# Transformer blocks with cross-attention and several mixture-of-experts layers on batched tokens

A Trainium2 kernel in raw Bass, and a series of changes to it. Each change is traced through the code, then its result is given.

The kernel runs in three phases: a loop of four trips over batch pairs, a loop over 64 experts with a ring of four buffers, and a second loop of four trips that finishes the outputs. In the first and third phases two slots, each with four PSUM banks, advance together: `run_pair` alternates their program segments at every `yield` on tensor, vector and scalar. Sync and gpsimd move data, with gpsimd scattering token numbers into `token_d` and gathering rows for the experts and the results. Semaphores wrapped in `Signal` order producers and consumers inside a trip, and at its end `iteration_end` and `release()` bring the engines together and clear the range of loop semaphores. The expert loop and the scatter and gather counts use semaphores outside that range, most with targets that grow with the trip number, while `idx_ready` and `rows_used` are cleared after each wait on gpsimd.

## The inputs

The reference program's inputs, by name, type and shape:

~~~text
x: float32 [8, 112, 256]
ctx_512: float32 [8, 375, 128]
L0_xattn_Wq: float32 [256, 256]
L0_xattn_bq: float32 [256]
L0_xattn_Wk: float32 [128, 256]
L0_xattn_bk: float32 [256]
L0_xattn_Wv: float32 [128, 256]
L0_xattn_bv: float32 [256]
L0_xattn_Wo: float32 [256, 256]
L0_xattn_bo: float32 [256]
L0_ffn_Wg: float32 [8, 256, 256]
L0_ffn_Wu: float32 [8, 256, 256]
L0_ffn_Wd: float32 [8, 256, 256]
L0_ffn_Wr: float32 [256, 8]
L0_ffn_temperature: float32 [1]
L1_xattn_ln1_g: float32 [256]
L1_xattn_ln1_b: float32 [256]
L1_xattn_ln2_g: float32 [256]
L1_xattn_ln2_b: float32 [256]
L1_xattn_a1_wq: float32 [16, 256, 32]
L1_xattn_a1_wk: float32 [16, 256, 32]
L1_xattn_a1_wv: float32 [16, 256, 32]
L1_xattn_a1_li1_w: float32 [512, 256]
L1_xattn_a1_li1_b: float32 [256]
L1_xattn_a1_lnx_g: float32 [256]
L1_xattn_a1_lnx_b: float32 [256]
L1_xattn_a1_lny_g: float32 [256]
L1_xattn_a1_lny_b: float32 [256]
L1_xattn_a1_ln3_g: float32 [256]
L1_xattn_a1_ln3_b: float32 [256]
L1_xattn_a1_li2_w: float32 [256, 1024]
L1_xattn_a1_li2_b: float32 [1024]
L1_xattn_a1_li3_w: float32 [1024, 256]
L1_xattn_a1_li3_b: float32 [256]
L1_xattn_a2_wq: float32 [16, 256, 32]
L1_xattn_a2_wk: float32 [16, 128, 32]
L1_xattn_a2_wv: float32 [16, 128, 32]
L1_xattn_a2_li1_w: float32 [512, 256]
L1_xattn_a2_li1_b: float32 [256]
L1_xattn_a2_lnx_g: float32 [256]
L1_xattn_a2_lnx_b: float32 [256]
L1_xattn_a2_lny_g: float32 [128]
L1_xattn_a2_lny_b: float32 [128]
L1_xattn_a2_ln3_g: float32 [256]
L1_xattn_a2_ln3_b: float32 [256]
L1_xattn_a2_li2_w: float32 [256, 1024]
L1_xattn_a2_li2_b: float32 [1024]
L1_xattn_a2_li3_w: float32 [1024, 256]
L1_xattn_a2_li3_b: float32 [256]
L1_ffn_router_w: float32 [64, 256]
L1_ffn_w_gate: float32 [64, 256, 192]
L1_ffn_w_up: float32 [64, 256, 192]
L1_ffn_w_down: float32 [64, 192, 256]
L1_ffn_ws_gate_up: float32 [256, 384]
L1_ffn_ws_down: float32 [192, 256]
L2_xattn_Wq: float32 [256, 256]
L2_xattn_Wkv: float32 [512, 128]
L2_xattn_Wo: float32 [256, 256]
L2_ffn_centroids: float32 [16, 256]
L2_ffn_expert_biases: float32 [16]
L2_ffn_Wr: float32 [16, 256, 256]
L2_ffn_br: float32 [16, 256]
L2_ffn_Ws: float32 [2, 256, 256]
L2_ffn_bs: float32 [2, 256]
L3_xattn_Wq: float32 [256, 256]
L3_xattn_bq: float32 [256]
L3_xattn_Wk: float32 [128, 256]
L3_xattn_bk: float32 [256]
L3_xattn_Wv: float32 [128, 256]
L3_xattn_bv: float32 [256]
L3_ffn_w_gate: int32 [768, 256]
L3_ffn_w_up: int32 [768, 256]
L3_ffn_w_down: int32 [256, 768]
~~~

## The kernel

This version passes the check below. Parts that the changes do not touch are left out, as marked.

~~~python
from contextlib import ExitStack
import concourse.bass as bass
from concourse import mybir
ALU = mybir.AluOpType
ACT = mybir.ActivationFunctionType
F32 = mybir.dt.float32
I32 = mybir.dt.int32
U32 = mybir.dt.uint32
AX_X = mybir.AxisListType.X
NB, TQ, DM = 8, 112, 256
TK, DC, KP = 375, 128, 125
KJ = TK // KP
NT = NB * TQ
NH = 16
E0, E1, E2 = 8, 64, 16
TOP1 = 8
F1 = 192
FH = F1 // 2
CAP = 128
NSLOT = E1 * CAP
DROPPED = float(1 << 20)
RING = 4
EPS = 1e-5
MAGIC = float(0x5f3759df - (1 << 22) - (1 << 31))
CENTER = 0.36787944117144233
LOWER, UPPER = 0.21231792754821915, 0.5
# ... lines 27 to 32 left out
WA, WA_N = layout([("q0", 512), ("k0", 256), ("v0", 256), ("o0", 512), ("r0", 16)]
# ... lines 34 to 37 left out
WC, WC_N = layout([("q3", 512), ("k3", 256), ("v3", 256), ("o3", 512), ("c2", 32)]
                  + [(f"p{e}", 1024) for e in range(E2 // 2)]
                  + [("ws", 1024), ("br", 256), ("q4", 512), ("k4", 256), ("v4", 256)])
WI_N = 3 * 1536
RING_N = 1280
RA, RA_N = layout([(n, DM) for n in ("bv0", "bo0", "ln1g", "ln1b", "ln2g", "ln2b", "o1b", "g1b", "o2b", "g2b")])
RC, RC_N = layout([(n, DM) for n in ("bs0", "bs1", "bv4")] + [("ebias", DM)])
CO, CO_N = layout([("bq0", 2), ("bk0", 2), ("x1g", 2), ("x1b", 2), ("y1g", 2), ("y1b", 2), ("n1g", 2), ("n1b", 2),
                   ("f1b", 8), ("x2g", 2), ("x2b", 2), ("y2g", 1), ("y2b", 1), ("n2g", 2), ("n2b", 2), ("f2b", 8),
                   ("bq4", 2), ("bk4", 2), ("even", 1), ("odd", 1), ("temp", 1)])
CS, CS_N = layout([("ident", 128), ("before", 128), ("after", 128), ("iota", E1)])
class Signal:
    def __init__(self, sem, step=1):
        self.sem, self.step = sem, step
        self.restart()
    def restart(self):
        self.sent, self.seen = 0, {}
    def by(self, ins):
        self.sent += 1
        ins.then_inc(self.sem, self.step)
    def wait(self, eng, n=1):
        self.skip(eng, n)
        eng.wait_ge(self.sem, self.seen[eng.engine] * self.step)
    def skip(self, eng, n=1):
        self.seen[eng.engine] = self.seen.get(eng.engine, 0) + n
CHANNELS = [
    "ctx_sums", "ctxT_ready", "z_ready", "xn_ready", "xnT_sums", "xnT_ready",
    "proj_v_sums", "proj_v_done", "proj_s_sums", "proj_s_done",
    "score_sums", "nmax_ready", "probs_ready", "probsT_sums", "probsT_ready", "av_sums",
    "o_ready", "oT_sums", "oT_ready", "out_sums",
    "gu_sums", "tanh_ready", "h_ready", "down_sums", "acc_done",
    "f1_sums", "gelu_ready", "f2_sums",
    "logit_sums", "logits_ready", "exp_ready", "mask_ready", "pos_sums", "slots_ready",
    "gate_ready", "gateT_sums", "gateT_ready", "pair_sums", "pair_done", "x_ready",
]
DMA_CHANNELS = ["loaded", "stored"]
def build(nc, T):
    x_d = T["x"].rearrange("b t d -> (b t) d")
    ctx_d = T["ctx"].rearrange("b (j p) d -> b p j d", p=KP)
    out_d = T["out"].rearrange("b t d -> (b t) d")
    with ExitStack() as ctx:
        def sb(name, shape, dt=F32):
            return ctx.enter_context(nc.sbuf_tensor(name, shape, dt))
        def sem(name):
            return ctx.enter_context(nc.semaphore(name))
        def dram(name, shape, dt=F32):
            return nc.dram_tensor(name, shape, dt, kind="Internal").ap()
# ... lines 85 to 90 left out
        W = sb("W", [128, WA_N + RA_N])
# ... lines 92 to 96 left out
        def w(name, a=None, table=WA):
            at, n = table[name]
            v = W[:, at:at + n]
            return v if a is None else v.rearrange("p (a b) -> p a b", a=a)
        def wc(name, a=None):
            return w(name, a, WC)
        def row(name, p=TQ, table=RA, base=WA_N):
            at, n = table[name]
            return W[0:p, base + at:base + at + n]
# ... lines 106 to 110 left out
        B0 = TOK0 + E1
        def work(n):
            nonlocal B0
            B0 += n
            assert B0 <= WA_N + RA_N
            return W[:, B0 - n:B0]
        ewg = [W[:, RING0 + r * RING_N:RING0 + r * RING_N + 768].rearrange("p (c n) -> p c n", c=2) for r in range(RING)]
        ewd = [W[0:FH, RING0 + r * RING_N + 768:RING0 + (r + 1) * RING_N].rearrange("p (c n) -> p c n", c=2) for r in range(RING)]
        expert_tokens = W[:, TOK0:TOK0 + E1].bitcast(U32)
        xg = [work(DM) for r in range(RING)]
        xidx = [work(1).bitcast(U32) for r in range(RING)]
        ey = [work(DM) for r in range(RING)]
        eT = [work(2 * CAP).rearrange("p (c t) -> p c t", c=2) for r in range(2)]
        eth, eh = [[work(2 * CAP)[0:FH].rearrange("p (c t) -> p c t", c=2) for r in range(2)] for _ in range(2)]
        ea = [work(2 * CAP)[0:FH].rearrange("p (c t) -> p c t", c=2) for r in range(2)]
        w3 = [W[:, FLT0 + 1536 * n:FLT0 + 1536 * (n + 1)] for n in range(3)]
        def col(name, c=0, p=128):
            at = CO[name][0] + c
            return cols[0:p, at:at + 1]
        def const(name):
            at, n = CS[name]
            return consts[:, at:at + n]
        ident = const("ident")
        banks = [ctx.enter_context(nc.psum_tensor(f"bank{n}", [128, 512], F32)) for n in range(8)]
        class Slot:
            pass
        slots = []
        first_sem = None
        for s in range(2):
            S = Slot()
            slots.append(S)
            S.s = s
            S.A, S.B, S.O, S.T = [banks[4 * s + n] for n in range(4)]
            f = lambda n, shape, dt=F32: sb(f"{n}_{s}", shape, dt)
            S.x, S.xn, S.x1, S.xo = f("x", [TQ, DM]), f("xn", [TQ, DM]), f("x1", [TQ, DM]), f("xo", [TQ, DM])
            S.xnT, S.ynT = f("xnT", [128, 2, TQ]), f("ynT", [128, 2, TQ])
            S.oc = f("oc", [128, 512])
            S.ctx = S.oc[0:KP, 0:KJ * DC].rearrange("p (j d) -> p j d", j=KJ)
# ... lines 149 to 167 left out
            S.i8 = f("i8", [TQ, 8], U32)
            S.slotf, S.idf, S.w8 = f("slotf", [TQ, 8]), f("idf", [TQ, 8]), f("w8", [TQ, 8])
            S.scat, S.slot = f("scat", [TQ, 8], U32), f("slotu", [TQ, 8], U32)
            S.tok = f("tok", [TQ, 1], U32)
            S.sc = f("sc", [TQ, 8])
            S.gT = f("gT", [E2, TQ])
        def K_self(S):
            return S.kv[:, 0:4 * TQ].rearrange("p (c t) -> p c t", c=4)
        loop_sems = []
        for S in slots:
            for n in CHANNELS + DMA_CHANNELS:
                g = Signal(sem(f"{n}_{S.s}"), 16 if n in DMA_CHANNELS else 1)
                loop_sems.append(g)
                S.__dict__[n] = g
        vstep = Signal(sem("vector_step"))
        sstep = Signal(sem("scalar_step"))
        arrived = Signal(sem("arrived"))
        loop_sems += [vstep, sstep, arrived]
        lo, hi = min(g.sem.num for g in loop_sems), max(g.sem.num for g in loop_sems)
        assert hi - lo + 1 == len(loop_sems)
        go = {e.engine: sem(f"go{n}") for n, e in enumerate((nc.sync, nc.tensor, nc.vector, nc.scalar))}
        const_in, vconst, ztab_in = sem("const_in"), sem("vconst"), sem("ztab_in")
        w_in = {n: sem(f"w_in_{n}") for n in ("attn0", "ffn0", "attn1", "attn2", "route1")}
        wc_in, wi_in, w3_ready = sem("wc_in"), sem("wi_in"), sem("w3_ready")
        for S in slots:
            S.scattered, S.gathered = sem(f"scattered_{S.s}"), sem(f"gathered_{S.s}")
        rtemp_ready = sem("rtemp_ready")
        slots_in = sem("slots_in")
        idx_ready = sem("idx_ready")
        ew_in = [sem(f"expert_w_in{r}") for r in range(RING)]
        xg_in = [sem(f"rows_in{r}") for r in range(RING)]
        rows_used = [sem(f"rows_used{r}") for r in range(RING)]
# ... lines 200 to 203 left out
        def restart():
            for g in loop_sems:
                g.restart()
        def iteration_end(eng):
            eng.drain().then_inc(arrived.sem, 1)
            eng.wait_ge(go[eng.engine], 1)
            eng.sem_clear(go[eng.engine])
        def run_pair(program, *args):
            live = [program(S, *args) for S in slots]
            while live:
                for g in list(live):
                    if next(g, live) is live:
                        live.remove(g)
        block = ctx.enter_context(nc.Block())
        @block.sync
        def _(sp):
            sp.dma_start(cols[:], T["cols"]).then_inc(const_in, 16)
            sp.dma_start(consts[:], T["consts"]).then_inc(const_in, 16)
            restart()
            with sp.Fori(0, NB // 2) as i:
                for S in slots:
                    S.loaded.by(sp.dma_start(S.x[:], x_d[bass.ds(i * 2 * TQ + S.s * TQ, TQ), :]))
                    S.loaded.by(sp.dma_start(S.ctx, ctx_d[bass.ds(i * 2 + S.s, 1)].rearrange("o p j d -> (o p) j d")))
                    S.loaded.by(sp.dma_start(S.tok[:], T["tokens"][bass.ds(i * 2 * TQ + S.s * TQ, TQ), :]))
                for S in slots:
                    rows = bass.ds(i * 2 * TQ + S.s * TQ, TQ)
                    S.slots_ready.wait(sp)
                    S.stored.by(sp.dma_start(xn1_d[rows, :], S.xn[:]))
                    S.stored.by(sp.dma_start(slot_d[rows, :], S.slot[:]))
                    S.stored.by(sp.dma_start(gate_d[rows, :], S.w8[:]))
                for S in slots:
                    rows = bass.ds(i * 2 * TQ + S.s * TQ, TQ)
                    S.x_ready.wait(sp)
                    sp.wait_ge(S.scattered, i * 16 * TOP1 + 16 * TOP1)
                    S.stored.by(sp.dma_start(xmid_d[rows, :], S.x[:]))
                for S in slots:
                    S.stored.wait(sp, 4)
                iteration_end(sp)
            def expert_weights(r, e):
                one = not isinstance(e, int)
                for dst, src in ((ewg[r], T["eg"]), (ewd[r], T["ed"])):
                    src = src[bass.ds(e, 1)].rearrange("o p n -> (o p) n") if one else src[e]
                    sp.dma_start(dst.rearrange("p c n -> p (c n)"), src).then_inc(ew_in[r], 16)
            def store_y(r, i):
                sp.wait_ge(ey_ready, i * RING + r + 1)
                y3 = y_d.rearrange("(p e) d -> p e d", e=E1)
                e = i * RING + r
                dst = y3[:, e, :] if isinstance(i, int) else y3[:, bass.ds(e, 1), :].rearrange("p o d -> p (o d)")
                sp.dma_start(dst, ey[r]).then_inc(y_out[r], 16)
            for r in range(RING):
                expert_weights(r, r)
            sp.dma_start(W[:, 0:WC_N], T["wc"]).then_inc(wc_in, 16)
            sp.dma_start(W[:, INT0:INT0 + WI_N].bitcast(I32), T["wi"]).then_inc(wi_in, 16)
            sp.dma_start(W[:, RC0:RC0 + RC_N], T["rc"].partition_broadcast(128)).then_inc(wc_in, 16)
            with sp.Fori(0, E1 // RING - 1) as i:
                for r in range(RING):
                    sp.wait_ge(ey_sums, i * RING + r + 1)
                    expert_weights(r, i * RING + RING + r)
                    store_y(r, i)
            for r in range(RING):
                store_y(r, E1 // RING - 1)
            restart()
            with sp.Fori(0, NB // 2) as i:
                for S in slots:
                    rows = bass.ds(i * 2 * TQ + S.s * TQ, TQ)
                    S.loaded.by(sp.dma_start(S.slot[:], slot_d[rows, :]))
                    S.loaded.by(sp.dma_start(S.w8[:], gate_d[rows, :]))
                    S.loaded.by(sp.dma_start(S.x[:], xmid_d[rows, :]))
                    S.loaded.by(sp.dma_start(S.ctx, ctx_d[bass.ds(i * 2 + S.s, 1)].rearrange("o p j d -> (o p) j d")))
                for S in slots:
                    S.x_ready.wait(sp)
                    S.stored.by(sp.dma_start(out_d[bass.ds(i * 2 * TQ + S.s * TQ, TQ), :], S.x[:]))
                for S in slots:
                    S.stored.wait(sp)
                iteration_end(sp)
        @block.gpsimd
        def _(pool):
            def release():
                pool.drain()
                pool.wait_ge(arrived.sem, 4)
                pool.sem_clear(range(lo, hi + 1))
                for g in go.values():
                    pool.sem_inc(g, 1)
            zero = slots[0].P[:, 0, 0:NSLOT // 128].bitcast(U32)
            pool.memset(zero, 0).then_inc(vconst, 1)
            pool.memset(ones[:], 1.0).then_inc(vconst, 1)
            pool.wait_ge(vconst, 1)
            pool.dma_start(token_d.rearrange("(p c) o -> p (c o)", p=128), zero).then_inc(ztab_in, 16)
            pool.wait_ge(ztab_in, 16)
            pool.memset(taken[:], 0.0).then_inc(vconst, 1)
            restart()
            with pool.Fori(0, NB // 2) as i:
                for S in slots:
                    S.loaded.wait(pool, 3)
                    S.slots_ready.wait(pool)
                    for k in range(TOP1):
                        pool.indirect_dma_start(
                            token_d, bass.IndirectOffsetOnAxis(ap=S.scat[:, k:k + 1], axis=0), S.tok[:], None,
                            bounds_check=NSLOT - 1, oob_is_err=False).then_inc(S.scattered, 16)
                release()
            pool.dma_start(expert_tokens, token_d.rearrange("(p e) o -> p (e o)", e=E1)).then_inc(slots_in, 16)
            pool.wait_ge(slots_in, 16)
            def gather(r, at):
                pool.indirect_dma_start(xg[r], None, xn1_d, bass.IndirectOffsetOnAxis(ap=at, axis=0)).then_inc(xg_in[r], 16)
            for r in range(RING):
                gather(r, expert_tokens[:, r:r + 1])
            with pool.Fori(0, E1 // RING - 1) as i:
                for r in range(RING):
                    pool.tensor_copy(xidx[r], W[:, bass.ds(i * RING + (TOK0 + RING + r), 1)].bitcast(U32)).then_inc(idx_ready, 1)
                    pool.wait_ge(idx_ready, 1)
                    pool.sem_clear(idx_ready)
                    pool.wait_ge(rows_used[r], 1)
                    pool.sem_clear(rows_used[r])
                    gather(r, xidx[r])
            for r in range(RING):
                pool.wait_ge(y_out[r], 16 * (E1 // RING))
            restart()
            with pool.Fori(0, NB // 2) as i:
                for S in slots:
                    S.loaded.wait(pool, 4)
                    for k in range(TOP1):
                        pool.indirect_dma_start(
                            S.y8[:, k, :], None, y_d, bass.IndirectOffsetOnAxis(ap=S.slot[:, k:k + 1], axis=0)
                        ).then_inc(S.gathered, 16)
                release()
        @block.tensor
        def _(pe):
            def mm(out, pairs, close=True):
                last = None
                for n, (l, r) in enumerate(pairs):
                    last = nc.tensor.matmul(out, l, r, start=n == 0, stop=n == len(pairs) - 1)
                return last
            def transpose_x(S):
                S.xn_ready.wait(pe)
                for c in range(2):
                    last = nc.tensor.transpose(S.T[:, c * TQ:(c + 1) * TQ], S.xn[:, c * 128:(c + 1) * 128], ident[0:TQ, 0:TQ])
                S.xnT_sums.by(last)
# ... lines 341 to 354 left out
            def attention(S, D, wq, wk, wv, wo, context, keys):
# ... lines 356 to 389 left out
                yield
                def score(h):
                    c, g, par = (h // 8, (h % 8) // 2, h % 2) if D == 16 else (h // 4, h % 4, 0)
                    lanes = slice(32 * g, 32 * g + 32)
                    bank = [S.A, S.B][h % 2]
                    S.score_sums.by(nc.tensor.matmul(bank[0:TQ, 0:keys], S.Q[lanes, 2 * par + c, :] if D == 16 else S.Q[lanes, c, :],
                                                     S.K[lanes, c, 0:keys] if keys == TK else K_self(S)[lanes, c, :],
                                                     start=True, stop=True))
                def turn(h):
                    S.probs_ready.wait(pe)
                    for j, (a, cnt) in enumerate(rows):
                        last = nc.tensor.transpose(S.T[0:cnt, j * TQ:(j + 1) * TQ], S.P[0:TQ, h % 2, a:a + cnt], ident[0:TQ, 0:TQ])
                    S.probsT_sums.by(last)
                def av(h):
                    S.probsT_ready.wait(pe)
                    last = mm(S.O[0:TQ, h * D:(h + 1) * D],
                              [(S.PT[0:cnt, h % 2, j, :], S.V[0:cnt, j, h * D:(h + 1) * D]) for j, (a, cnt) in enumerate(rows)])
                    if h == NH - 1:
                        S.av_sums.by(last)
                score(0)
                for h in range(NH):
                    if h + 1 < NH:
                        score(h + 1)
                    if h >= 1:
                        av(h - 1)
                    turn(h)
                    yield
                av(NH - 1)
                yield
                S.o_ready.wait(pe)
                for c in range(nc_):
                    last = nc.tensor.transpose(S.T[:, c * TQ:(c + 1) * TQ], S.o[:, c * 128:(c + 1) * 128], ident[0:TQ, 0:TQ])
                S.oT_sums.by(last)
                yield
                S.oT_ready.wait(pe)
                wo3 = wo.rearrange("p (c n) -> p c n", c=nc_)
                S.out_sums.by(mm(S.A[0:TQ, 0:DM], [(S.oT[:, c, :], wo3[:, c, :]) for c in range(nc_)]))
# ... lines 427 to 455 left out
            def mlp(S, w1, w2):
                S.xnT_ready.wait(pe)
                w13, w23 = w1.rearrange("p (c n) -> p c n", c=2), w2.rearrange("p (c n) -> p c n", c=8)
                for half in range(2):
# ... lines 460 to 465 left out
                for half in range(2):
                    S.gelu_ready.wait(pe)
                    for n in range(4):
                        m = 4 * half + n
                        last = nc.tensor.matmul(S.O[0:TQ, 0:DM], S.hT[:, m, :], w23[:, m, :], start=m == 0, stop=m == 7)
                S.f2_sums.by(last)
                yield
            def logits(S, wr, n):
                S.xnT_ready.wait(pe)
                w3_ = wr.rearrange("p (c n) -> p c n", c=2)
                S.logit_sums.by(mm(S.O[0:TQ, 0:n], [(S.xnT[:, c, :], w3_[:, c, :]) for c in range(2)]))
            def pair3(v, a):
                return v.rearrange("p (a b) -> p a b", a=a)
            def phase_a(S):
                pe.wait_ge(const_in, 32)
                transpose_context(S, S.ctx, S.loaded, 3)
                yield
                S.ctxT_ready.wait(pe)
                transpose_context(S, S.z, S.z_ready, 1)
                yield
                S.ctxT_ready.wait(pe)
                transpose_x(S)
                pe.wait_ge(w_in["attn0"], 32)
                yield
                yield from attention(S, 16, w("q0"), w("k0"), w("v0"), w("o0"), S.ctxT[:], TK)
                transpose_x(S)
                yield
                pe.wait_ge(w_in["ffn0"], 16)
                logits(S, w("r0"), E0)
                yield
                yield from glu(S, [tuple(pair3(w(f"e{e}")[:, n * 512:(n + 1) * 512], 2) for n in range(3)) for e in range(E0)],
                               128, True)
                transpose_x(S)
                yield
                pe.wait_ge(w_in["attn1"], 16)
                yield from attention(S, 32, w("q1"), w("k1"), w("v1"), w("o1"), S.ynT[:], TQ)
                transpose_x(S)
                yield
                yield from mlp(S, w("f1"), w("g1"))
                transpose_x(S)
                yield
                pe.wait_ge(w_in["attn2"], 16)
                yield from attention(S, 32, w("q2"), w("k2"), w("v2"), w("o2"), S.yT[:], TK)
                transpose_x(S)
                yield
                yield from mlp(S, w("f2"), w("g2"))
                transpose_x(S)
                yield
                pe.wait_ge(w_in["route1"], 16)
                logits(S, w("r1"), E1)
                s3, d3 = w("s1", 2), w("d1", 2)
                yield
                S.mask_ready.wait(pe)
                S.pos_sums.by(mm(S.T[0:TQ, 0:E1], [(const("before")[0:TQ, 0:TQ], S.r[1][:]), (ones[:], S.r[3][:])]))
                yield from glu(S, [(s3[:, :, 0:F1], s3[:, :, F1:2 * F1], d3)], FH, False)
# ... lines 521 to 531 left out
            def free_rows(r, i):
                pe.wait_ge(eT_ready, i * RING + r + 1)
                nc.tensor.nop().then_inc(rows_used[r], 1)
# ... lines 535 to 542 left out
            def down(r, i, n):
                pe.wait_ge(eh_ready, i * RING + RING * (n - 1) + r + 1)
                last = mm(banks[4 + r % 2][:, 0:DM], [(eh[r % 2][:, c, :], ewd[r][:, c, :]) for c in range(2)])
                last.then_inc(ey_sums, 1)
# ... lines 547 to 602 left out
            def phase_c(S):
                transpose_context(S, S.ctx, S.loaded, 4)
                yield
                S.ctxT_ready.wait(pe)
                transpose_x(S)
                yield
                yield from attention(S, 16, wc("q3"), wc("k3"), wc("v3"), wc("o3"), S.ctxT[:], TK)
                transpose_x(S)
                yield
                logits(S, wc("c2"), E2)
                yield
                S.gate_ready.wait(pe)
                S.gateT_sums.by(nc.tensor.transpose(S.T[0:E2, 0:TQ], S.r[3][:, 0:E2], ident[0:TQ, 0:TQ]))
                yield from experts2(S)
                transpose_x(S)
                yield
                yield from attention_one(S)
                transpose_x(S)
                yield
                pe.wait_ge(w3_ready, 1)
                S.xnT_ready.wait(pe)
                g3, u3 = w3[0].rearrange("p (c n) -> p c n", c=2), w3[1].rearrange("p (c n) -> p c n", c=2)
                d3 = w3[2].rearrange("p (c n) -> p c n", c=6)
                yield from glu(S, [(g3[:, :, 256 * g:256 * g + 256], u3[:, :, 256 * g:256 * g + 256], d3[:, 2 * g:2 * g + 2, :])
                                   for g in range(3)], 128, False)
# ... lines 628 to 633 left out
        def _(act):
            def load(name, a, b):
                act.dma_start(W[:, a:b], T["wa"][:, a:b]).then_inc(w_in[name], 16)
            load("attn0", 0, WA["r0"][0])
            act.dma_start(W[:, WA_N:WA_N + RA_N], T["ra"].partition_broadcast(128)).then_inc(w_in["attn0"], 16)
            load("ffn0", WA["r0"][0], WA["q1"][0])
            load("attn1", WA["q1"][0], WA["q2"][0])
            load("attn2", WA["q2"][0], WA["r1"][0])
            load("route1", WA["r1"][0], WA_N)
            def keys(S, nk, out, bias):
                S.proj_s_sums.wait(act)
                bank = [S.B, S.T][nk % 2]
                if bias is None:
                    S.proj_s_done.by(nc.scalar.activation(out, bank[:, 0:TK], ACT.Copy))
                else:
                    S.proj_s_done.by(nc.scalar.activation(out, bank[:, 0:TK], ACT.Identity, bias=bias))
            def softmax(S, heads, nkeys):
                for h in range(heads):
                    S.nmax_ready.wait(act)
                    S.probs_ready.by(nc.scalar.activation(
                        S.P[0:TQ, h % 2, 0:nkeys], [S.A, S.B][h % 2][0:TQ, 0:nkeys], ACT.Exp,
                        bias=S.nmax[:, h:h + 1], accum_out=S.rs[:, h:h + 1]))
                    yield
            def tanh(S, groups, M):
                for g in range(groups):
                    S.gu_sums.wait(act)
                    bank = [S.A, S.B][g % 2]
                    S.tanh_ready.by(nc.scalar.activation(S.th[0:M, 2 * (g % 2):2 * (g % 2) + 2, :],
                                                         bank[0:M, 0:2 * TQ].rearrange("p (c t) -> p c t", c=2), ACT.Tanh, scale=0.5))
                    yield
            def gelu(S, bias):
                for half in range(2):
                    S.f1_sums.wait(act)
                    for n in range(4):
                        m = 4 * half + n
# ... lines 669 to 672 left out
            def phase_a(S):
                act.wait_ge(const_in, 32)
                for m in range(2):
                    keys(S, m, S.K[:, m, :], col("bk0", m))
                yield
                yield from softmax(S, NH, TK)
                S.logits_ready.wait(act)
                S.exp_ready.by(nc.scalar.activation(S.r[1][:, 0:E0], S.r[0][:, 0:E0], ACT.Tanh, scale=0.5))
                yield
                S.logits_ready.wait(act)
                nc.scalar.activation(S.r[2][:, 0:E0], S.r[0][:, 0:E0], ACT.Exp, scale=-1.0 / 0.1)
                S.exp_ready.by(nc.scalar.activation(S.r[3][:, 0:E0], S.r[0][:, 0:E0], ACT.Exp, scale=-1.0 / 0.3))
                yield
                yield from tanh(S, E0, 128)
                S.proj_s_sums.wait(act)
                S.proj_s_done.by(nc.scalar.activation(K_self(S), S.B[:, 0:4 * TQ].rearrange("p (c t) -> p c t", c=4), ACT.Copy))
                yield
                yield from softmax(S, NH, TQ)
                yield from gelu(S, "f1b")
                for m in range(4):
                    keys(S, m, S.K[:, m, :], None)
                yield
                yield from softmax(S, NH, TK)
                yield from gelu(S, "f2b")
                S.logits_ready.wait(act)
                S.exp_ready.by(nc.scalar.activation(S.r[0][:], S.O[0:TQ, 0:E1], ACT.Exp, bias=S.sc[:, 0:1], accum_out=S.sc[:, 1:2]))
                yield
                yield from tanh(S, 1, FH)
# ... lines 701 to 704 left out
            def expert(r, i):
                act.wait_ge(egu_sums, i * RING + r + 1)
                nc.scalar.activation(eth[r % 2], banks[2 + r % 2][0:FH, 0:256].rearrange("p (c t) -> p c t", c=2),
                                     ACT.Tanh, scale=0.5).then_inc(etanh, 1)
            def output(r, i):
                act.wait_ge(ey_sums, i * RING + r + 1)
                act.wait_ge(y_out[r], i * 16)
                nc.scalar.activation(ey[r], banks[4 + r % 2][:, 0:DM], ACT.Copy).then_inc(ey_ready, 1)
            expert(0, 0)
            with act.Fori(0, E1 // RING - 1) as i:
                for r in range(RING):
                    if r + 1 < RING:
                        expert(r + 1, i)
                    else:
                        expert(0, i + 1)
                    output(r, i)
            for r in range(RING):
                if r + 1 < RING:
                    expert(r + 1, E1 // RING - 1)
                output(r, E1 // RING - 1)
            def phase_c(S):
                for m in range(2):
                    keys(S, m, S.K[:, m, :], None)
                yield
                yield from softmax(S, NH, TK)
                S.logits_ready.wait(act)
                S.exp_ready.by(nc.scalar.activation(S.r[0][:, 0:E2], S.r[1][:, 0:E2], ACT.Exp, bias=S.sc[:, 0:1], accum_out=S.sc[:, 1:2]))
                yield
                for m in range(2):
                    keys(S, m, S.K[:, m, :], col("bk4", m))
                yield
                yield from softmax(S, 1, TK)
                yield from tanh(S, 3, 128)
# ... lines 738 to 742 left out
        def _(v):
            def then(ins):
                vstep.by(ins)
                vstep.wait(v)
# ... lines 747 to 788 left out
            def values(S, js, width, bank, p, bias=None):
                S.proj_v_sums.wait(v)
                src = bank[0:p, 0:len(js) * width].rearrange("p (j n) -> p j n", j=len(js))
                dst = S.V[0:p, js[0]:js[-1] + 1, 0:width]
# ... lines 793 to 798 left out
            def heads(S, D, nkeys, nheads=NH):
                rows = [(0, nkeys)] if nkeys == TQ else [(j * KP, KP) for j in range(KJ)]
                p = rows[0][1]
                def nmax(h):
                    S.score_sums.wait(v)
                    S.nmax_ready.by(v.tensor_reduce(S.nmax[:, h:h + 1], [S.A, S.B][h % 2][0:TQ, 0:nkeys], AX_X, ALU.max, negate=True))
                def turned(h):
                    S.probsT_sums.wait(v)
                    if nkeys == TQ:
                        last = v.tensor_tensor(S.PT[0:TQ, h % 2, 0, :], S.T[0:TQ, 0:TQ], const("after")[0:TQ, 0:TQ], ALU.mult)
                    else:
                        last = v.tensor_copy(S.PT[0:p, h % 2, :, :], S.T[0:p, 0:KJ * TQ].rearrange("p (j t) -> p j t", j=KJ))
                    S.probsT_ready.by(last)
                nmax(0)
                for h in range(nheads):
                    if h + 1 < nheads:
                        nmax(h + 1)
                    yield
                    turned(h)
                S.av_sums.wait(v)
                then(v.reciprocal(S.rinv[:, 0:nheads], S.rs[:, 0:nheads]))
            def attention_end(S, D):
                n = NH * D
                S.o_ready.by(v.tensor_tensor(S.o[:, 0:n].rearrange("p (h d) -> p h d", h=NH),
                                             S.O[0:TQ, 0:n].rearrange("p (h d) -> p h d", h=NH),
                                             S.rinv[:].unsqueeze(2).broadcast_to([TQ, NH, D]), ALU.mult))
                yield
                S.oT_sums.wait(v)
                c = n // 128
                S.oT_ready.by(v.tensor_copy(S.oT[:, 0:c, :], S.T[:, 0:c * TQ].rearrange("p (c t) -> p c t", c=c)))
                yield
                S.out_sums.wait(v)
            def glu(S, groups, M, per_group, weights=None):
                def added(g):
                    S.down_sums.wait(v)
                    if per_group:
                        ins = v.scalar_tensor_tensor(S.x[:], [S.O, S.T][g % 2][0:TQ, 0:DM], weights[:, g:g + 1], S.x[:], ALU.mult, ALU.add)
                        S.acc_done.by(ins)
                        S.acc_done.wait(v)
                    elif g == groups - 1:
                        then(v.tensor_tensor(S.x[:], S.x[:], S.O[0:TQ, 0:DM], ALU.add))
# ... lines 840 to 861 left out
            def reduce(out, src):
                then(v.tensor_reduce(out, src, AX_X, ALU.add))
            def route0(S):
# ... lines 865 to 875 left out
                yield
                S.exp_ready.wait(v)
                then(v.tensor_tensor(S.w8[:], r2, S.idf[:], ALU.mult))
                reduce(c(0), S.w8[:])
# ... lines 880 to 888 left out
                reduce(c(2), S.w8[:])
                then(v.tensor_scalar(c(2), c(2), 1e-8, None, ALU.max))
                then(v.reciprocal(c(2), c(2)))
                then(v.tensor_scalar(S.w8[:], S.w8[:], c(2), None, ALU.mult))
            def route1(S):
                S.logit_sums.wait(v)
                S.logits_ready.by(v.tensor_reduce(S.sc[:, 0:1], S.O[0:TQ, 0:E1], AX_X, ALU.max, negate=True))
                yield
                S.exp_ready.wait(v)
                then(v.reciprocal(S.sc[:, 2:3], S.sc[:, 1:2]))
                then(v.tensor_scalar(S.r[0][:], S.r[0][:], S.sc[:, 2:3], None, ALU.mult))
                then(v.max(S.g8[:], S.r[0][:]))
                then(v.max_index(S.i8[:], S.g8[:], S.r[0][:]))
                then(v.match_replace(S.r[1][:], S.g8[:], S.r[0][:], -2.0))
                then(v.tensor_scalar(S.r[1][:], S.r[1][:], -2.0, None, ALU.is_equal))
                then(v.tensor_copy(S.r[3][:], taken[:]))
                ins = v.tensor_tensor(taken[:], taken[:], S.r[1][:], ALU.add)
                S.mask_ready.by(ins)
                S.mask_ready.wait(v)
                reduce(S.sc[:, 3:4], S.g8[:])
                then(v.reciprocal(S.sc[:, 3:4], S.sc[:, 3:4]))
                then(v.tensor_scalar(S.w8[:], S.g8[:], S.sc[:, 3:4], None, ALU.mult))
                then(v.tensor_copy(S.idf[:], S.i8[:]))
                yield
                S.pos_sums.wait(v)
                then(v.tensor_scalar(S.r[0][:], S.T[0:TQ, 0:E1], float(CAP), DROPPED, ALU.is_ge, ALU.mult))
                then(v.scalar_tensor_tensor(S.r[2][:], S.T[0:TQ, 0:E1], float(E1), S.r[0][:], ALU.mult, ALU.add))
                then(v.tensor_tensor(S.r[2][:], S.r[2][:], const("iota")[0:TQ, :], ALU.add))
                for k in range(TOP1):
                    then(v.scalar_tensor_tensor(S.r[0][:], const("iota")[0:TQ, :], S.idf[:, k:k + 1], S.r[2][:],
                                                ALU.is_equal, ALU.mult, accum_out=S.slotf[:, k:k + 1]))
                then(v.tensor_copy(S.scat[:], S.slotf[:]))
                then(v.tensor_scalar(S.idf[:], S.slotf[:], float(NSLOT), None, ALU.is_lt))
                then(v.tensor_tensor(S.w8[:], S.w8[:], S.idf[:], ALU.mult))
                then(v.tensor_tensor(S.slotf[:], S.slotf[:], S.idf[:], ALU.mult))
                S.slots_ready.by(v.tensor_copy(S.slot[:], S.slotf[:]))
# ... lines 925 to 928 left out
            def phase_a(S):
# ... lines 930 to 993 left out
                yield
                S.f2_sums.wait(v)
                add_row(S, S.xo[:], S.O, "g2b", S.xo[:])
                then(v.tensor_tensor(S.xo[:], S.xo[:], S.x1[:], ALU.add))
# ... lines 998 to 1011 left out
            def rows(r, i, n):
                v.wait_ge(eT_sums, i * RING + RING * (n - 1) + r + 1)
                v.tensor_copy(eT[r % 2], banks[r % 2][:, 0:256].rearrange("p (c t) -> p c t", c=2)).then_inc(eT_ready, 1)
            def hidden(r, i):
                gate, up = [banks[2 + r % 2][0:FH, n * 256:(n + 1) * 256].rearrange("p (c t) -> p c t", c=2) for n in range(2)]
                v.wait_ge(etanh, i * RING + r + 1)
                v.scalar_tensor_tensor(ea[r % 2], eth[r % 2], 1.0, gate, ALU.add, ALU.mult).then_inc(ea_ready, 1)
                v.wait_ge(ea_ready, i * RING + r + 1)
                v.scalar_tensor_tensor(eh[r % 2], ea[r % 2], 0.5, up, ALU.mult, ALU.mult).then_inc(eh_ready, 1)
            rows(0, 0, 1)
            rows(1, 0, 1)
            with v.Fori(0, E1 // RING - 1) as i:
                for r in range(RING):
                    hidden(r, i)
                    rows((r + 2) % RING, i, 1 + (r + 2) // RING)
# ... lines 1027 to 1033 left out
            def route2(S):
                r0, r1, r3 = S.r[0], S.r[1], S.r[3]
                S.logit_sums.wait(v)
                then(v.tensor_tensor(r1[:, 0:E2], S.O[0:TQ, 0:E2], row("ebias", TQ, RC, RC0)[:, 0:E2], ALU.add))
                S.logits_ready.by(v.tensor_reduce(S.sc[:, 0:1], r1[:, 0:E2], AX_X, ALU.max, negate=True))
                yield
                S.exp_ready.wait(v)
                then(v.reciprocal(S.sc[:, 2:3], S.sc[:, 1:2]))
                then(v.tensor_scalar(r0[:, 0:E2], r0[:, 0:E2], S.sc[:, 2:3], None, ALU.mult))
                top_mask(S, r0[:], E2, 2, r3[:])
                S.gate_ready.by(v.tensor_tensor(r3[:, 0:E2], r3[:, 0:E2], r0[:, 0:E2], ALU.mult))
                S.gate_ready.wait(v)
                S.gateT_sums.wait(v)
                S.gateT_ready.by(v.tensor_copy(S.gT[:], S.T[0:E2, 0:TQ]))
                then(v.tensor_tensor(S.x[:], S.x[:], S.xn[:], ALU.add))
            def phase_c(S, i):
                S.loaded.wait(v, 4)
                v.wait_ge(S.gathered, i * 16 * TOP1 + 16 * TOP1)
                for k in range(TOP1):
                    then(v.scalar_tensor_tensor(S.x[:], S.y8[:, k, :], S.w8[:, k:k + 1], S.x[:], ALU.mult, ALU.add))
                S.ctx_sums.wait(v)
                S.ctxT_ready.by(v.tensor_copy(S.ctxT[:], S.T[:, 0:TK]))
                yield
                yield from norm_turn(S, S.x[:])
                yield
                queries(S, 16, None, 0.25)
                values(S, [0, 1], DM, S.O, KP)
                values(S, [2], DM, S.A, KP)
                yield
                yield from heads(S, 16, TK)
                yield from attention_end(S, 16)
                add_row(S, S.x[:], S.A, None, S.x[:])
                yield from norm_turn(S, S.x[:])
                yield
                yield from route2(S)
                for e in range(E2):
                    bank = [S.B, S.O, S.A, S.T][(e // 2) % 4]
                    if e % 2 == 0:
                        S.pair_sums.wait(v)
                    ins = v.scalar_tensor_tensor(S.x[:], bank[0:TQ, (e % 2) * DM:(e % 2 + 1) * DM], S.r[3][:, e:e + 1], S.x[:],
                                                 ALU.mult, ALU.add)
                    if e % 2:
                        S.pair_done.by(ins)
                        S.pair_done.wait(v)
                        yield
                    else:
                        then(ins)
                S.pair_sums.wait(v, 2)
                S.pair_done.by(v.scalar_tensor_tensor(S.xo[:], S.B[0:TQ, 0:DM], 1.0, row("bs0", TQ, RC, RC0), ALU.mult, ALU.add))
                S.pair_done.wait(v)
                then(v.tensor_tensor(S.xo[:], S.xo[:], row("bs1", TQ, RC, RC0), ALU.add))
                then(v.scalar_tensor_tensor(S.x[:], S.xo[:], 0.5, S.x[:], ALU.mult, ALU.add))
                S.pair_done.by(v.tensor_tensor(S.x[:], S.x[:], S.O[0:TQ, 0:DM], ALU.add))
                S.pair_done.wait(v)
                yield from norm_turn(S, S.x[:])
                queries(S, DM, "bq4", None)
                values(S, [0, 1], DM, S.O, KP, row("bv4", KP, RC, RC0))
                values(S, [2], DM, S.A, KP, row("bv4", KP, RC, RC0))
                yield from heads(S, DM, TK, 1)
                then(v.scalar_tensor_tensor(S.x[:], S.O[0:TQ, 0:DM], S.rinv[:, 0:1], S.x[:], ALU.mult, ALU.add))
                yield from norm_turn(S, S.x[:])
                yield
                yield from glu(S, 3, 128, False)
                S.x_ready.by(v.tensor_copy(S.sc[:, 0:1], S.x[:, 0:1]))
            v.wait_ge(wc_in, 32)
            restart()
            with v.Fori(0, NB // 2) as i:
                run_pair(phase_c, i)
                iteration_end(v)
def kernel(**inputs):
    import numpy as np
    import concourse.bacc as bacc
    from concourse.bass_utils import run_bass_kernel_spmd as run
    g = {n: np.ascontiguousarray(a) for n, a in inputs.items()}
    def chunks(a, p=128):
# ... lines 1109 to 1111 left out
        return out
    def heads(a):
        return a.transpose(1, 0, 2).reshape(a.shape[1], -1)
    def column(a):
        return a.reshape(-1, 128).T
    def wide(a, n):
        out = np.zeros((a.shape[0], n), a.dtype)
        out[:, 0:a.shape[1]] = a
        return out
# ... lines 1121 to 1150 left out
    consts = [np.eye(128), n[:, None] < n[None, :], n[:, None] > n[None, :], np.tile(np.arange(E1), (128, 1))]
# ... lines 1152 to 1165 left out
    tensors = {n[3:]: nc.dram_tensor(n, a.shape, mybir.dt.from_np(a.dtype), kind="ExternalInput").ap() for n, a in arrays.items()}
    tensors["out"] = nc.dram_tensor("out", (NB, TQ, DM), F32, kind="ExternalOutput").ap()
# ... lines 1168 to 1170 left out
~~~

## The check

Each version is built for the chip and then run in the instruction-level simulator with its race detector on. The run must end, and the outputs must be finite and agree with the reference within bounds. A version can fail by a data race (a PSUM bank conflict among them), a semaphore race, a deadlock, NaN or inf, wrong values, a read of memory that it has not written, or a refusal by the build. The simulator fills memory that was never written with NaN and refuses most reads of bytes that still belong to an earlier tile.

## Change 1, to the kernel above

~~~diff
--- before.py
+++ after.py
@@ -234,7 +234,6 @@
                 for S in slots:
                     rows = bass.ds(i * 2 * TQ + S.s * TQ, TQ)
                     S.x_ready.wait(sp)
-                    sp.wait_ge(S.scattered, i * 16 * TOP1 + 16 * TOP1)
                     S.stored.by(sp.dma_start(xmid_d[rows, :], S.x[:]))
                 for S in slots:
                     S.stored.wait(sp, 4)
~~~

The sync engine no longer waits on S.scattered before it stores S.x to xmid_d, so the scatter DMAs still increment that semaphore but the first loop holds no wait on it. Two things are to be checked: whether every scatter into token_d has landed before gpsimd loads expert_tokens, and whether the scatters have finished with S.tok and S.scat before the next iteration rewrites them.

In each trip gpsimd issues `TOP1` = 8 scatters per slot, each adding 16 to `S.scattered`: 128 per slot and trip. The semaphore is not in `loop_sems`, so `pool.sem_clear(range(lo, hi + 1))` leaves its count growing to 512 over four trips. After both slots comes `release()`, whose first line is `pool.drain()`. The Trainium skill, page "PSUM — Partial Sum Buffer", says that a drain waits for the engine to go fully idle; on gpsimd this includes the semaphores of its software-queued DMAs reaching the queued counts. The load of `expert_tokens` stands after the fourth `release()`, so every scatter has landed in `token_d` before it.

`S.tok` is rewritten by sync's load and `S.scat` by `then(v.tensor_copy(S.scat[:], S.slotf[:]))`, both in the next trip. Sync and vector first pass `eng.wait_ge(go[eng.engine], 1)`. Only `release()` raises `go`, and it does so behind its drain. The scatters have therefore finished with both buffers before either writer starts.

Verdict: it passes the check.

Result: the version passed the check.

## Change 2, on top of change 1

~~~diff
--- before.py
+++ after.py
@@ -70,7 +70,7 @@
     "logit_sums", "logits_ready", "exp_ready", "mask_ready", "pos_sums", "slots_ready",
     "gate_ready", "gateT_sums", "gateT_ready", "pair_sums", "pair_done", "x_ready",
 ]
-DMA_CHANNELS = ["loaded", "stored"]
+DMA_CHANNELS = ["loaded", "stored", "scattered", "gathered"]
 def build(nc, T):
     x_d = T["x"].rearrange("b t d -> (b t) d")
     ctx_d = T["ctx"].rearrange("b (j p) d -> b p j d", p=KP)
@@ -122,7 +122,7 @@
         ey = [work(DM) for r in range(RING)]
         eT = [work(2 * CAP).rearrange("p (c t) -> p c t", c=2) for r in range(2)]
         eth, eh = [[work(2 * CAP)[0:FH].rearrange("p (c t) -> p c t", c=2) for r in range(2)] for _ in range(2)]
-        ea = [work(2 * CAP)[0:FH].rearrange("p (c t) -> p c t", c=2) for r in range(2)]
+        ea = work(2 * CAP)[0:FH].rearrange("p (c t) -> p c t", c=2)
         w3 = [W[:, FLT0 + 1536 * n:FLT0 + 1536 * (n + 1)] for n in range(3)]
         def col(name, c=0, p=128):
             at = CO[name][0] + c
@@ -189,8 +189,6 @@
         const_in, vconst, ztab_in = sem("const_in"), sem("vconst"), sem("ztab_in")
         w_in = {n: sem(f"w_in_{n}") for n in ("attn0", "ffn0", "attn1", "attn2", "route1")}
         wc_in, wi_in, w3_ready = sem("wc_in"), sem("wi_in"), sem("w3_ready")
-        for S in slots:
-            S.scattered, S.gathered = sem(f"scattered_{S.s}"), sem(f"gathered_{S.s}")
         rtemp_ready = sem("rtemp_ready")
         slots_in = sem("slots_in")
         idx_ready = sem("idx_ready")
@@ -296,9 +294,11 @@
                     S.loaded.wait(pool, 3)
                     S.slots_ready.wait(pool)
                     for k in range(TOP1):
-                        pool.indirect_dma_start(
+                        S.scattered.by(pool.indirect_dma_start(
                             token_d, bass.IndirectOffsetOnAxis(ap=S.scat[:, k:k + 1], axis=0), S.tok[:], None,
-                            bounds_check=NSLOT - 1, oob_is_err=False).then_inc(S.scattered, 16)
+                            bounds_check=NSLOT - 1, oob_is_err=False))
+                for S in slots:
+                    S.scattered.wait(pool, TOP1)
                 release()
             pool.dma_start(expert_tokens, token_d.rearrange("(p e) o -> p (e o)", e=E1)).then_inc(slots_in, 16)
             pool.wait_ge(slots_in, 16)
@@ -321,9 +321,10 @@
                 for S in slots:
                     S.loaded.wait(pool, 4)
                     for k in range(TOP1):
-                        pool.indirect_dma_start(
-                            S.y8[:, k, :], None, y_d, bass.IndirectOffsetOnAxis(ap=S.slot[:, k:k + 1], axis=0)
-                        ).then_inc(S.gathered, 16)
+                        S.gathered.by(pool.indirect_dma_start(
+                            S.y8[:, k, :], None, y_d, bass.IndirectOffsetOnAxis(ap=S.slot[:, k:k + 1], axis=0)))
+                for S in slots:
+                    S.gathered.wait(pool, TOP1)
                 release()
         @block.tensor
         def _(pe):
@@ -1014,9 +1015,9 @@
             def hidden(r, i):
                 gate, up = [banks[2 + r % 2][0:FH, n * 256:(n + 1) * 256].rearrange("p (c t) -> p c t", c=2) for n in range(2)]
                 v.wait_ge(etanh, i * RING + r + 1)
-                v.scalar_tensor_tensor(ea[r % 2], eth[r % 2], 1.0, gate, ALU.add, ALU.mult).then_inc(ea_ready, 1)
+                v.scalar_tensor_tensor(ea, eth[r % 2], 1.0, gate, ALU.add, ALU.mult).then_inc(ea_ready, 1)
                 v.wait_ge(ea_ready, i * RING + r + 1)
-                v.scalar_tensor_tensor(eh[r % 2], ea[r % 2], 0.5, up, ALU.mult, ALU.mult).then_inc(eh_ready, 1)
+                v.scalar_tensor_tensor(eh[r % 2], ea, 0.5, up, ALU.mult, ALU.mult).then_inc(eh_ready, 1)
             rows(0, 0, 1)
             rows(1, 0, 1)
             with v.Fori(0, E1 // RING - 1) as i:
@@ -1045,9 +1046,9 @@
                 S.gateT_sums.wait(v)
                 S.gateT_ready.by(v.tensor_copy(S.gT[:], S.T[0:E2, 0:TQ]))
                 then(v.tensor_tensor(S.x[:], S.x[:], S.xn[:], ALU.add))
-            def phase_c(S, i):
+            def phase_c(S):
                 S.loaded.wait(v, 4)
-                v.wait_ge(S.gathered, i * 16 * TOP1 + 16 * TOP1)
+                S.gathered.wait(v, TOP1)
                 for k in range(TOP1):
                     then(v.scalar_tensor_tensor(S.x[:], S.y8[:, k, :], S.w8[:, k:k + 1], S.x[:], ALU.mult, ALU.add))
                 S.ctx_sums.wait(v)
@@ -1097,7 +1098,7 @@
             v.wait_ge(wc_in, 32)
             restart()
             with v.Fori(0, NB // 2) as i:
-                run_pair(phase_c, i)
+                run_pair(phase_c)
                 iteration_end(v)
 def kernel(**inputs):
     import numpy as np
~~~

S.scattered and S.gathered become loop signals that gpsimd waits on before release(), the vector engine's gathered wait follows suit, and ea shrinks to one buffer. Two things are to be checked: whether each scatter and gather increment has landed and been waited for before release() clears the range, and whether the next hidden() writes ea only after the previous one has read it.

`DMA_CHANNELS` now puts `S.scattered` and `S.gathered` into `loop_sems`, so both lie between `lo` and `hi`. In a trip gpsimd issues 8 scatters per slot, each adding 16, and `S.scattered.wait(pool, TOP1)` asks for 128. The trip's increments have landed before `release()`, which then drains and clears the whole range, so `S.scattered` returns to 0.

A gpsimd drain compares each semaphore with the running count of what the software descriptor generator has queued on it. `sem_clear` changes the semaphore only, and no printed line resets the queued count. In the first trip both stand at 128. In the second trip eight more scatters raise the queued count to 256, while the cleared semaphore climbs to 128. The explicit wait passes, but `pool.drain()` cannot be satisfied, and `go` is not raised.

The single `ea` is a second fault: the next `hidden()` overwrites it with no wait tied to the previous read. That code runs after the first loop, so the drain is met first.

Verdict: it fails with a semaphore race.

Result: the version failed with a semaphore race.

~~~text
SemaphoreRace: Pool (I-353) drains, which waits for semaphore $142 scattered_0 to reach 256, the software DGE's count for the DMAs it queued on it, but the semaphore is at 128 after being decremented or cleared without a dma_reset: on hardware Pool is still waiting (dma_reset the semaphore before clearing it).
~~~

## Change 3, to the kernel above

~~~diff
--- before.py
+++ after.py
@@ -708,8 +708,10 @@
                                      ACT.Tanh, scale=0.5).then_inc(etanh, 1)
             def output(r, i):
                 act.wait_ge(ey_sums, i * RING + r + 1)
-                act.wait_ge(y_out[r], i * 16)
+                act.wait_ge(y_out[r], i * 16 + 16)
                 nc.scalar.activation(ey[r], banks[4 + r % 2][:, 0:DM], ACT.Copy).then_inc(ey_ready, 1)
+            for r in range(RING):
+                act.sem_inc(y_out[r], 16)
             expert(0, 0)
             with act.Fori(0, E1 // RING - 1) as i:
                 for r in range(RING):
~~~

The scalar engine adds 16 to each y_out semaphore before the expert loop, and output() waits for a count 16 higher than before. Two things are to be checked: whether gpsimd's wait for 16 * (E1 // RING) on y_out[r] still covers the last store_y before y_d is gathered, and whether output() rewrites ey[r] only after its previous store has landed.

Each ring position makes E1 // RING = 16 stores, worth 256 on `y_out[r]`, and `act.sem_inc(y_out[r], 16)` lifts the total to 272. gpsimd's wait for 256 is met with 15 stores landed and does not cover the sixteenth. Each gather also stands behind `S.loaded.wait(pool, 4)`, on loads that sync issues after its last `store_y`. A store spans 128 partitions and the `S.slot` load 112; 16 divides both, so each uses all 16 DMA engines. The Trainium skill, page "DMA: Bandwidth & Descriptors", states that rings are consumed in order and that an engine's semaphore increment lands only after its every earlier write. The full `S.loaded` count therefore covers the last stores into `y_d`.

Before `output(r, i)` at most i stores of position r have been issued, because the next one waits for the `ey_ready` that this call raises. The count can reach i * 16 + 16 only when all i have landed. For i = 0 the initial 16 suffices. `ey[r]` is rewritten after its store.

Verdict: it passes the check.

Result: the version passed the check.

## Change 4, to the kernel above

~~~diff
--- before.py
+++ after.py
@@ -407,12 +407,13 @@
                     if h == NH - 1:
                         S.av_sums.by(last)
                 score(0)
+                score(1)
                 for h in range(NH):
-                    if h + 1 < NH:
-                        score(h + 1)
                     if h >= 1:
                         av(h - 1)
                     turn(h)
+                    if h + 2 < NH:
+                        score(h + 2)
                     yield
                 av(NH - 1)
                 yield
~~~

In attention, score(1) now follows score(0) before the head loop, and each pass issues score(h + 2) after turn(h) instead of score(h + 1) at its start. Two things are to be checked: whether nmax(h) and the Exp have finished reading the bank that score(h + 2) overwrites, and whether the resulting tensor-engine order across both slots leaves no circular wait with vector and scalar.

On one slot tensor ran `score(0)`, `score(1)`, `turn(0)`, then `score(2)`, `av(0)`, `turn(1)`. The new loop emits the same sequence, with `yield` now behind `score(h + 2)`. That matmul writes `[S.A, S.B][h % 2]`, the bank of head h. In front of it `turn(h)` waits on `S.probs_ready`, which the Exp of head h raises after reading that bank. The Exp itself waits on `S.nmax_ready`, raised by `nmax(h)` from the same bank. Both readers have finished before the overwrite.

Across slots `run_pair` alternates segments at each `yield`, and the slots own separate banks through `banks[4 * s + n]`. The only instruction that moves ahead of the other slot's segment is `score(h + 2)`, which contains a matmul and an increment but no wait. It cannot hold up the other slot. Each attention still raises `S.score_sums` 16 times, and the waits on tensor, vector and scalar keep their order. No wait gains a predecessor that itself waits, so no circle can form.

Verdict: it passes the check.

Result: the version passed the check.

## Change 5, on top of change 3

~~~diff
--- before.py
+++ after.py
@@ -60,17 +60,8 @@
         eng.wait_ge(self.sem, self.seen[eng.engine] * self.step)
     def skip(self, eng, n=1):
         self.seen[eng.engine] = self.seen.get(eng.engine, 0) + n
-CHANNELS = [
-    "ctx_sums", "ctxT_ready", "z_ready", "xn_ready", "xnT_sums", "xnT_ready",
-    "proj_v_sums", "proj_v_done", "proj_s_sums", "proj_s_done",
-    "score_sums", "nmax_ready", "probs_ready", "probsT_sums", "probsT_ready", "av_sums",
-    "o_ready", "oT_sums", "oT_ready", "out_sums",
-    "gu_sums", "tanh_ready", "h_ready", "down_sums", "acc_done",
-    "f1_sums", "gelu_ready", "f2_sums",
-    "logit_sums", "logits_ready", "exp_ready", "mask_ready", "pos_sums", "slots_ready",
-    "gate_ready", "gateT_sums", "gateT_ready", "pair_sums", "pair_done", "x_ready",
-]
-DMA_CHANNELS = ["loaded", "stored"]
+class Slot:
+    pass
 def build(nc, T):
     x_d = T["x"].rearrange("b t d -> (b t) d")
     ctx_d = T["ctx"].rearrange("b (j p) d -> b p j d", p=KP)
@@ -132,14 +123,36 @@
             return consts[:, at:at + n]
         ident = const("ident")
         banks = [ctx.enter_context(nc.psum_tensor(f"bank{n}", [128, 512], F32)) for n in range(8)]
-        class Slot:
-            pass
         slots = []
-        first_sem = None
+        loop_sems = []
         for s in range(2):
             S = Slot()
+            S.s = s
             slots.append(S)
-            S.s = s
+            def signal(name, step=1):
+                loop_sems.append(Signal(sem(f"{name}_{s}"), step))
+                return loop_sems[-1]
+            S.ctx_sums, S.ctxT_ready, S.z_ready, S.xn_ready = [
+                signal(n) for n in ("ctx_sums", "ctxT_ready", "z_ready", "xn_ready")]
+            S.xnT_sums, S.xnT_ready, S.proj_v_sums, S.proj_v_done = [
+                signal(n) for n in ("xnT_sums", "xnT_ready", "proj_v_sums", "proj_v_done")]
+            S.proj_s_sums, S.proj_s_done, S.score_sums, S.nmax_ready = [
+                signal(n) for n in ("proj_s_sums", "proj_s_done", "score_sums", "nmax_ready")]
+            S.probs_ready, S.probsT_sums, S.probsT_ready, S.av_sums = [
+                signal(n) for n in ("probs_ready", "probsT_sums", "probsT_ready", "av_sums")]
+            S.o_ready, S.oT_sums, S.oT_ready, S.out_sums = [
+                signal(n) for n in ("o_ready", "oT_sums", "oT_ready", "out_sums")]
+            S.gu_sums, S.tanh_ready, S.h_ready, S.down_sums = [
+                signal(n) for n in ("gu_sums", "tanh_ready", "h_ready", "down_sums")]
+            S.acc_done, S.f1_sums, S.gelu_ready, S.f2_sums = [
+                signal(n) for n in ("acc_done", "f1_sums", "gelu_ready", "f2_sums")]
+            S.logit_sums, S.logits_ready, S.exp_ready, S.mask_ready = [
+                signal(n) for n in ("logit_sums", "logits_ready", "exp_ready", "mask_ready")]
+            S.pos_sums, S.slots_ready, S.gate_ready, S.gateT_sums = [
+                signal(n) for n in ("pos_sums", "slots_ready", "gate_ready", "gateT_sums")]
+            S.gateT_ready, S.pair_sums, S.pair_done, S.x_ready = [
+                signal(n) for n in ("gateT_ready", "pair_sums", "pair_done", "x_ready")]
+            S.loaded, S.stored = signal("loaded", 16), signal("stored", 16)
             S.A, S.B, S.O, S.T = [banks[4 * s + n] for n in range(4)]
             f = lambda n, shape, dt=F32: sb(f"{n}_{s}", shape, dt)
             S.x, S.xn, S.x1, S.xo = f("x", [TQ, DM]), f("xn", [TQ, DM]), f("x1", [TQ, DM]), f("xo", [TQ, DM])
@@ -173,12 +186,6 @@
             S.gT = f("gT", [E2, TQ])
         def K_self(S):
             return S.kv[:, 0:4 * TQ].rearrange("p (c t) -> p c t", c=4)
-        loop_sems = []
-        for S in slots:
-            for n in CHANNELS + DMA_CHANNELS:
-                g = Signal(sem(f"{n}_{S.s}"), 16 if n in DMA_CHANNELS else 1)
-                loop_sems.append(g)
-                S.__dict__[n] = g
         vstep = Signal(sem("vector_step"))
         sstep = Signal(sem("scalar_step"))
         arrived = Signal(sem("arrived"))
~~~

The channel name lists are replaced by explicit signal() assignments on each Slot inside the slot loop, and Slot moves to module level. Two things are to be checked: whether the semaphores in loop_sems still occupy one unbroken number range for release() to clear, and whether every signal used later is bound to its own semaphore per slot, with step 16 for S.loaded and S.stored.

`signal` appends a `Signal` to `loop_sems` as it takes the semaphore. Ten lists of four names plus `S.loaded` and `S.stored` give 42 per slot, equal to the 40 + 2 names of the old lists. Two slots make 84, and `vstep`, `sstep` and `arrived` make 87. Between these calls the printed slot body takes tensors through `f` and no semaphore; `S.scattered` and `S.gathered` are taken after `arrived`. The numbers stay unbroken, `assert hi - lo + 1 == len(loop_sems)` holds, and `release()` clears only these 87.

`signal` reads `s` when it is called, within the pass that set it, so names end in 0 for the first Slot and 1 for the second. Every list unpacks four targets from four names in the same order, and all 40 channels occur once. `Slot()` makes a new object per pass, and the module-level class holds no attributes to share. The default step is 1, while `signal("loaded", 16), signal("stored", 16)` keep the DMA step.

Verdict: it passes the check.

Result: the version passed the check.
